# A change to a kernel

A Trainium2 kernel in raw Bass for eight cores. Each change is traced through the code before it is run; then its result is given, and at the end why.

## The inputs

The reference program's inputs, by name, type and shape, before any split over the cores:

~~~text
x: float32 [128, 32, 512]
itok_B_0_15: int32 [128]
itok_B_3_7: int32 [128]
itok_B_2_6: int32 [128]
itok_B_0_7: int32 [128]
itok_B_2182_4065: int32 [128]
_lenS: int32 [128]
L0_cond_weights: float32 [16, 32, 32]
L1_cond_A: float32 [8, 512, 16]
L1_cond_B: float32 [8, 16, 512]
L2_cond_W_gate: float32 [1376, 512]
L2_cond_W_up: float32 [1376, 512]
L2_cond_W_down: float32 [512, 1376]
L2_cond_A_gate: float32 [1, 16, 16, 512]
L2_cond_B_gate: float32 [1, 16, 1376, 16]
L2_cond_A_up: float32 [1, 16, 16, 512]
L2_cond_B_up: float32 [1, 16, 1376, 16]
L2_cond_A_down: float32 [1, 16, 16, 1376]
L2_cond_B_down: float32 [1, 16, 512, 16]
L3_cond_W_sess: float32 [8, 32, 64]
L3_cond_b_sess: float32 [8, 64]
L3_cond_W2: float32 [64, 32]
L3_cond_b2: float32 [32]
~~~

## The kernel

This version passes the check below. Parts that the changes do not touch are left out, as marked.

~~~python
import numpy as np
import concourse.bass as bass
import concourse.mybir as mybir
F32, R32, I32 = mybir.dt.float32, mybir.dt.float32r, mybir.dt.int32
ALU, ACT = mybir.AluOpType, mybir.ActivationFunctionType
CORES = 8
BATCH, CH, T = 128, 32, 512
P = 128
NB = BATCH // CORES
NT = NB * CH
G = NT // P
GB = P // CH
Q = 2
QB = NB // Q
QT = NT // Q
KH = T // P
F = 1376
FC = -(-F // P)
RK = 16
NA0, NA1, NA2, NS = 16, 8, 16, 8
HID, SRC = 64, 32
SIDE = P // 2
SCALE2 = 0.5
EARLY = 4
B0 = EARLY * 2 * P
B1 = 2 * F - B0 + T
DEFER = 5
NOW = FC - DEFER
PARTS = [(g, 0, T) for g in range(G - 1)] + [(G - 1, 0, T // 2), (G - 1, T // 2, T // 2)]
LATE = len(PARTS) - 1
DVE_LOW = (2, LATE)
WRAW, WRING, BRING, DRAW, DRING, ARING = 3, 2, 3, 3, 5, 6
WARM = 7
ADRAW = 3
AW = 32
AS = NB * RK // AW
AU = (FC + 1) // 2
AD_FROM, AD_OVER = 2, 2
RANK_LAG = 3
B3_AT = 3
I_C0, I_C3, I_C2, I_C1, I_LEN, I_SEQ, I_S, I_P0, I_P3, I_P2, I_PD, I_CD = 0, 4, 12, 14, 30, 38, 42, 43, 44, 45, 46, 47
I_CA, I_PA = I_CD + AS, I_CD + AS + G
NI = I_PA + G
K_ID, K_CH, K_AD = 0, P, P + 1
NK = P + 2
def width(c):
    return min(P, F - c * P)
def build_program():
    from contextlib import ExitStack
    nc = bass.Bass("TRN2", target_bir_lowering=False)
    def given(name, shape, dt=F32):
        return nc.dram_tensor(name, shape, dt, kind="ExternalInput").ap()
    x = given("x", [NT, T])
    ids = given("ids", [P, NI], I32)
    consts = given("consts", [P, NK])
    mask8_t = given("mask8_t", [P, QT])
    w0t = given("w0t", [NA0 * CH * GB, P])
    b1t = given("b1t", [P, KH * P])
    a1t = given("a1t", [P, T])
    agu_t = given("agu_t", [2 * NA2 * RK, T])
    ad_t = given("ad_t", [NA2 * RK * GB, FC * AW])
    bt0_t = given("bt0_t", [NA2 * RK, B0])
    bt1_t = given("bt1_t", [NA2 * RK, B1])
# ... lines 64 to 69 left out
    out = nc.dram_tensor("out", [NT, T], F32, kind="ExternalOutput").ap()
    ctx = ExitStack()
    with ctx:
        def sb(name, shape, dt):
            return ctx.enter_context(nc.sbuf_tensor(name, shape, dt))
        def sem(name):
            return ctx.enter_context(nc.semaphore(name))
        def sems(name, n):
            return [sem(f"{name}{i}") for i in range(n)]
        def f(ap):
            return ap.bitcast(F32)
        def at(place):
            here = [place]
            def alloc(name, shape, dt):
                n = 4
                for s in shape[1:]:
                    n *= s
                t = nc.alloc_sbuf_tensor_at(name, shape, dt, offset=here[0])
                here[0] += -(-n // 32) * 32
                return t
            return alloc
        kc = sb("kc", [P, NK], F32)
        mask8 = sb("mask8", [P, QT], F32)
        lead = sb("lead", [P, 1], F32)
        identr = sb("identr", [P, P], R32)
        idt = sb("idt", [P, NI], I32)
        idx0, idx3, idx2 = sb("idx0", [P, G], I32), sb("idx3", [P, 2 * G], I32), sb("idx2", [P, Q], I32)
        idxa, idxd = sb("idxa", [P, G], I32), sb("idxd", [P, AS], I32)
        chosen1 = sb("chosen1", [P, NB], F32)
        live = sb("live", [P, 2 * G], F32)
        seqf = sb("seqf", [P, G], F32)
        steps = sb("steps", [P, T], F32)
        b3raw, b3col = sb("b3raw", [NB, P], F32), sb("b3col", [P, 2 * G], F32)
        b2col = sb("b2col", [P, 1], F32)
        w2raw, w2h, w2l = sb("w2raw", [P, 3 * HID], F32), sb("w2h", [P, 3 * HID], R32), sb("w2l", [P, 3 * HID], R32)
        ident = kc[:, K_ID:K_ID + P]
        at_x = nc.sbuf_base
        xth, xtl = sb("xth", [P, KH, NT], R32), sb("xtl", [P, KH, NT], R32)
        place = at(at_x)
# ... lines 109 to 121 left out
        place = at(at_bt0)
# ... lines 123 to 126 left out
        b1raw, b1h, b1l = sb("b1raw", [P, KH * P], F32), sb("b1h", [P, KH * P], R32), sb("b1l", [P, KH * P], R32)
        a1raw, a1h, a1l = sb("a1raw", [P, T], F32), sb("a1h", [P, T], R32), sb("a1l", [P, T], R32)
        place = at(at_l1)
        w3raw, bdl = place("w3raw", [P, 2 * G, P], F32), place("bdl", [P, G, T], R32)
        at_w0 = nc.sbuf_base
        bdh = sb("bdh", [P, G, T], R32)
        place = at(at_w0)
        w0raw, w0i = place("w0raw", [P, G, P], F32), place("w0i", [P, G, P], F32)
        at_bt1 = nc.sbuf_base
        btraw1 = sb("btraw1", [P, Q, B1], F32)
        agt = at(at_bt1)("agt", [P, G, KH * P], F32)
        at_act = nc.sbuf_base
        actr = sb("actr", [P, ARING, 2, NT], R32)
        acth, actl = actr[:, :, 0, :], actr[:, :, 1, :]
        xraw = at(at_act)("xraw", [P, G, T], F32)
        place = at(at_act)
        x2full = place("x2full", [P, KH, NT], F32)
        tgm = place("tgm", [P, 2, NT], F32)
        adraw = at(at_act + ADRAW * 2 * NT * 4)("adraw", [P, AS, FC * AW], F32)
        assert AS * FC * AW <= (ARING - ADRAW) * 2 * NT
        at_wd = nc.sbuf_base
        wdh, wdl = sb("wdh", [P, DRING, T], R32), sb("wdl", [P, DRING, T], R32)
        aguraw = at(at_wd)("aguraw", [P, G, T], F32)
        at_wgu = nc.sbuf_base
        wgraw = sb("wgraw", [P, WRAW, 2 * KH * P], F32)
        wgh, wgl = sb("wgh", [P, WRING, 2 * KH * P], R32), sb("wgl", [P, WRING, 2 * KH * P], R32)
        bth, btl = sb("bth", [P, BRING, Q, 2 * P], R32), sb("btl", [P, BRING, Q, 2 * P], R32)
        place = at(at_wgu)
# ... lines 155 to 158 left out
        xp = ctx.enter_context(nc.psum_tensor("xp", [P, G, T], F32))
        turn = [ctx.enter_context(nc.psum_tensor(f"turn{i}", [P, 512], F32)) for i in range(3)]
        rank = ctx.enter_context(nc.psum_tensor("rank", [P, 512], F32))
        def x3_sums(n):
            g, a, w = PARTS[n]
            return xp[:, 0, 0:w] if n == LATE else xp[:, g, a:a + w]
        def x3_kept(n):
            return x3f[:, n, :] if n < G - 1 else x3_sums(n)
        def steps_of(n):
            _, a, w = PARTS[n]
            return slice(a, a + w)
        def hidden(n, h):
            if n < G - 1:
                return [[turn[0], turn[1]], [turn[2], rank]][n % 2][h][:]
            w = PARTS[n][2]
            return (rank if n == LATE else turn[2])[:, h * w:(h + 1) * w]
        def mlp_out(n):
            if n < G - 1:
                return hidden(n, 0)
            w = PARTS[n][2]
            return turn[2][:, 0:w] if n == LATE else xp[:, 1, 0:w]
        def second_low(n):
            return (s_gl_dve, DVE_LOW.index(n) + 1) if n in DVE_LOW else (s_gl[1], n + 1 - len([i for i in DVE_LOW if i < n]))
        def before(n):
            return min(n - 2, 1)
        d_ids, d_consts, d_small, d_mask = sem("d_ids"), sem("d_consts"), sem("d_small"), sem("d_mask")
        d_x, d_w0 = sems("d_x", G), sems("d_w0", G)
        d_b1, d_a1 = sem("d_b1"), sem("d_a1")
        d_agu = sems("d_agu", G)
        d_ad, d_bt0, d_bt1, d_w3, d_b3 = (sem(f"d_{n}") for n in ("ad", "bt0", "bt1", "w3", "b3"))
        d_wgu, d_wd = sems("d_wgu", WRAW), sems("d_wd", DRAW)
        d_out = sems("d_out", 2)
        s_warm, s_idx, s_cols, s_steps, s_identr = sem("s_warm"), sem("s_idx"), sem("s_cols"), sem("s_steps"), sem("s_identr")
        s_w0i, s_zero, s_x2f = sem("s_w0i"), sem("s_zero"), sem("s_x2f")
        s_l1wh, s_b1l, s_a1l = sem("s_l1wh"), sem("s_b1l"), sem("s_a1l")
        s_l0, s_x1h, s_x1l, s_x2h, s_x2l = (sem(f"s_{n}") for n in ("l0", "x1h", "x1l", "x2h", "x2l"))
        s_l1a, s_l1b = sem("s_l1a"), sem("s_l1b")
        s_t1m, s_t1h, s_t1l = sem("s_t1m"), sem("s_t1h"), sem("s_t1l")
        s_agut, s_agt = sem("s_agut"), sem("s_agt")
# ... lines 198 to 211 left out
        TURNS = ([("agu", 0), ("t1", 1), ("agu", 1), ("agu", 2), ("agu", 3)]
                 + [(n, c) for c in range(B3_AT + 1) for n in ("gate", "up")]
                 + [("b3", 0)] + [(n, c) for c in range(B3_AT + 1, FC) for n in ("gate", "up")])
        def bank(what):
            return turn[TURNS.index(what) % 3]
        def bank_free(eng, what):
            i = TURNS.index(what)
            if i < 3:
                return
            n, u = TURNS[i - 3]
            eng.wait_ge({"t1": s_t1m, "agu": s_agt, "b3": s_b3c, "gate": s_sil, "up": s_mul}[n], u + 1)
        def side(odd):
            return slice(odd * SIDE, (odd + 1) * SIDE)
        def tokens(ap, odd):
            return ap.rearrange("p (q o n) -> p q o n", o=2, n=P)[:, :, odd, :]
        def half(ap, q):
            return ap[:, :, q * QT:(q + 1) * QT]
        def xp_half(q):
            return xp[:, 2 * q:2 * q + 2, :].rearrange("p b (k n) -> p (b k) n", k=2)
        def t1_bank(q):
            return bank(("t1", q)) if q else rank
        def cols(q):
            return slice(q * QT, (q + 1) * QT)
        def wgu_cols(c):
            return slice(2 * KH * P * c, 2 * KH * P * c + 2 * KH * width(c))
        def raw_b(c):
            m = 2 * width(c)
            return btraw0[:, :, 2 * P * c:2 * P * c + m] if c < EARLY else btraw1[:, :, 2 * P * c - B0:2 * P * c - B0 + m]
        def ad_chunks(u):
            return 2 * u, min(FC, 2 * u + 2)
        def ad_at(c):
            turn_of = c - AD_FROM
            return range(AU * turn_of // AD_OVER, AU * (turn_of + 1) // AD_OVER) if 0 <= turn_of < AD_OVER else range(0)
        def ad_piece(ap, u):
            a, z = ad_chunks(u)
            return ap[:, a:z, :]
        def b_arrived(eng, c):
            eng.wait_ge(*((d_bt0, 16 * Q) if c < EARLY else (d_bt1, 16 * Q)))
        block = ctx.enter_context(nc.Block())
        @block.sync
        def _(sp):
            sp.dma_start(idt[:], ids).then_inc(d_ids, 16)
            def load_x(g):
                sp.dma_start(xraw[:, g, :], x[g * P:(g + 1) * P, :]).then_inc(d_x[g], 16)
            sp.dma_start(kc[:], consts).then_inc(d_consts, 16)
            load_x(0)
            load_x(1)
            sp.dma_start(b1raw[:], b1t).then_inc(d_b1, 16)
            sp.wait_ge(d_x[0], 16)
            load_x(2)
            sp.wait_ge(d_w0[0], 16)
            load_x(3)
            def load_wgu(c):
                if c >= WRAW:
                    sp.wait_ge(s_wgl, c - WRAW + 1)
                sp.dma_start(wgraw[:, c % WRAW, 0:2 * KH * width(c)], wgu_t[:, wgu_cols(c)]).then_inc(d_wgu[c % WRAW], 16)
            def load_wd(c):
                if c >= DRAW:
                    sp.wait_ge(s_wdl, c - DRAW + 1)
                sp.dma_start(wdraw[0:width(c), c % DRAW, :], wd_t[c * P:c * P + width(c), :]).then_inc(d_wd[c % DRAW], 16)
            sp.wait_ge(d_w0[1], 16)
            sp.dma_start(a1raw[:], a1t).then_inc(d_a1, 16)
            sp.wait_ge(d_agu[1], 16)
            load_wgu(0)
            sp.dma_start(mask8[:], mask8_t).then_inc(d_mask, 16)
            sp.wait_ge(d_bt0, 16 * Q)
            load_wgu(1)
            load_wd(0)
            for dst, src in ((w2raw, w2t), (b2col, b2t)):
                sp.dma_start(dst[:], src).then_inc(d_small, 16)
            for c in range(1, FC):
                if c + 1 < FC:
                    load_wgu(c + 1)
                load_wd(c)
            for n, (g, _, _) in enumerate(PARTS):
                sp.wait_ge(*((s_f2, n + 1) if n < G - 1 else (s_f2_last, n - G + 2)))
                sp.dma_start(out[g * P:(g + 1) * P, steps_of(n)], fo[:, g % 2, steps_of(n)]).then_inc(d_out[g % 2], 16)
            for i, done in enumerate(d_out):
                sp.wait_ge(done, 16 * len([g for g, _, _ in PARTS if g % 2 == i]))
        @block.gpsimd
        def _(pool):
            def gather(dst, table, idx, col, done, rows=P):
                nc.gpsimd.indirect_dma_start(
                    dst, None, table, bass.IndirectOffsetOnAxis(idx[0:rows, col:col + 1], 0)).then_inc(done, 16)
            nc.gpsimd.iota(steps[:], pattern=[[1, T]], base=0, channel_multiplier=0,
                           allow_small_or_imprecise_dtypes=True).then_inc(s_steps, 1)
            pool.wait_ge(s_idx, 1)
            for g in range(G):
                gather(w0raw[:, g, :], w0t, idx0, g, d_w0[g])
            pool.wait_ge(s_idx, 5)
            for g in range(G):
                gather(aguraw[:, g, :], agu_t, idxa, g, d_agu[g])
            def low(dst, src, high, s):
                nc.gpsimd.tensor_tensor(dst, src, f(high), ALU.subtract).then_inc(s, 1)
            def b_low(c):
                pool.wait_ge(s_bth, c + 1)
                m = 2 * width(c)
                low(btl[:, c % BRING, :, 0:m], raw_b(c), bth[:, c % BRING, :, 0:m], s_btl)
            def act_low(c):
                pool.wait_ge(s_acth, c + 1)
                m = width(c)
                low(actl[0:m, c % ARING, :], actf[0:m, c % 2, :], acth[0:m, c % ARING, :], s_actl)
            for q in range(Q):
                gather(btraw0[:, q, :], bt0_t, idx2, q, d_bt0)
            def ad_gathers(a, z):
                for b in range(a, z):
                    gather(adraw[:, b, :], ad_t, idxd, b, d_ad)
            pool.wait_ge(s_l1b, Q)
            ad_gathers(0, 2)
            b_low(0)
# ... lines 322 to 340 left out
            def gelu_low(n):
                g, t = PARTS[n][0], steps_of(n)
                pool.wait_ge(s_gh[1], n + 1)
                if n >= 2:
                    pool.wait_ge(s_o, before(n) + 1)
                low(gl[:, g % 2, 1, t], graw[:, g % 2, 1, t], gh[:, g % 2, 1, t], second_low(n)[0])
            def residual(n):
                pool.wait_ge(s_f1, n + 1)
                nc.gpsimd.tensor_tensor(fo[:, n % 2, :], x3_kept(n), fo[:, n % 2, :], ALU.add).then_inc(s_f2, 1)
# ... lines 350 to 356 left out
        def _(act):
            def copy(dst, src, s):
                nc.scalar.activation(dst, src, ACT.Copy).then_inc(s, 1)
            def w_high(c):
                act.wait_ge(d_wgu[c % WRAW], 16 * (c // WRAW + 1))
                if c >= WRING:
                    act.wait_ge(s_up, c - WRING + 1)
                m = 2 * KH * width(c)
                copy(wgh[:, c % WRING, 0:m], wgraw[:, c % WRAW, 0:m], s_wgh)
            def b_high(c):
                b_arrived(act, c)
                if c >= BRING:
                    act.wait_ge(s_up, c - BRING + 1)
                m = 2 * width(c)
                copy(bth[:, c % BRING, :, 0:m], raw_b(c), s_bth)
# ... lines 372 to 378 left out
            def silu(c):
                act.wait_ge(s_gate, c + 1)
                if c >= 2:
                    act.wait_ge(s_mul, c - 1)
                nc.scalar.activation(sil[0:width(c), c % 2, :], bank(("gate", c))[0:width(c), :], ACT.Silu).then_inc(s_sil, 1)
# ... lines 384 to 390 left out
            def x1_high(q):
                act.wait_ge(s_l0, 2 * q + 2)
                copy(half(xth, q), xp_half(q), s_x1h)
            def t1_high(q):
                act.wait_ge(s_t1m, q + 1)
                copy(t1h[:, cols(q)], tm[:, cols(q)], s_t1h)
            def x2_high(q):
                act.wait_ge(s_l1b, q + 1)
                copy(half(xth, q), xp_half(q), s_x2h)
            def x2_full(q):
                act.wait_ge(s_l1b, q + 1)
                copy(half(x2full, q), xp_half(q), s_x2f)
            def agu_copy(g):
                act.wait_ge(s_agut, g + 1)
                copy(agt[:, g, :], bank(("agu", g))[:], s_agt)
            def ad_high(u):
                if u == 0:
                    act.wait_ge(s_adt, AS)
                copy(ad_piece(adh, u), ad_piece(adt, u), s_adh)
            def tg_high(w):
                act.wait_ge(s_tgm, 2 * (w + 1))
                copy(tgu_h[:, w, :], tgm[:, w, :], s_tgh)
            act.wait_ge(s_warm, 1)
            nc.scalar.activation(lead[:], tm[:, 0:1], ACT.Copy)
            act.wait_ge(d_b1, 16)
            copy(b1h[:], b1raw[:], s_l1wh)
            act.wait_ge(d_consts, 16)
            copy(identr[:], ident, s_identr)
            x1_high(0)
            x1_high(1)
            act.wait_ge(d_a1, 16)
            copy(a1h[:], a1raw[:], s_l1wh)
            t1_high(0)
            agu_copy(0)
# ... lines 425 to 505 left out
        def _(dve):
            def low(dst, src, high, s):
                nc.vector.tensor_tensor(dst, src, f(high), ALU.subtract).then_inc(s, 1)
            def w_low(c):
                dve.wait_ge(s_wgh, c + 1)
                m = 2 * KH * width(c)
                low(wgl[:, c % WRING, 0:m], wgraw[:, c % WRAW, 0:m], wgh[:, c % WRING, 0:m], s_wgl)
            def wd_low(c):
                dve.wait_ge(s_wdh, c + 1)
                m = width(c)
                low(wdl[0:m, c % DRING, :], wdraw[0:m, c % DRAW, :], wdh[0:m, c % DRING, :], s_wdl)
            def mul(c):
                dve.wait_ge(s_sil, c + 1)
                dve.wait_ge(s_up, c + 1)
                if c >= 2:
                    dve.wait_ge(s_actl, c - 1)
                m = width(c)
                nc.vector.tensor_tensor(actf[0:m, c % 2, :], bank(("up", c))[0:m, :], sil[0:m, c % 2, :], ALU.mult).then_inc(s_mul, 1)
            def w0_plus(g):
                dve.wait_ge(d_w0[g], 16)
                nc.vector.tensor_tensor(w0i[:, g, :], w0raw[:, g, :], ident, ALU.add).then_inc(s_w0i, 1)
            def x1_low(q):
                dve.wait_ge(s_x1h, q + 1)
                low(half(xtl, q), xp_half(q), half(xth, q), s_x1l)
            def t1_mask(q):
                dve.wait_ge(s_l1a, q + 1)
                nc.vector.tensor_tensor(
                    tm[:, cols(q)].rearrange("p (b c) -> p b c", c=CH), t1_bank(q)[:, 0:QT].rearrange("p (b c) -> p b c", c=CH),
                    chosen1[:, q * QB:(q + 1) * QB].unsqueeze(2).broadcast_to([P, QB, CH]), ALU.mult).then_inc(s_t1m, 1)
            def t1_low(q):
                dve.wait_ge(s_t1h, q + 1)
                low(t1l[:, cols(q)], tm[:, cols(q)], t1h[:, cols(q)], s_t1l)
            def x2_low(q):
                dve.wait_ge(s_x2h, q + 1)
                low(half(xtl, q), xp_half(q), half(xth, q), s_x2l)
            def ad_turn(b):
                nc.vector.transpose(adt[:, :, b * AW:(b + 1) * AW], adraw[:, b, :].rearrange("p (c s) -> p c s", s=AW)).then_inc(s_adt, 1)
            def ad_low(u):
                dve.wait_ge(s_adh, u + 1)
                low(ad_piece(adl, u), ad_piece(adt, u), ad_piece(adh, u), s_adl)
            def tg_mask(w):
                if w == 0:
                    dve.wait_ge(s_l2a, 1)
                    dve.wait_ge(s_zero, 1)
                    dve.wait_ge(d_mask, 16)
                for odd in range(2):
                    src = odd ^ w
                    nc.vector.scalar_tensor_tensor(
                        out=tokens(tgm[side(odd), w, :], odd), in0=tokens(rank[side(src)], odd), scalar=SCALE2,
                        in1=mask8[side(src), src * P:src * P + P].unsqueeze(1).broadcast_to([SIDE, Q, P]),
                        op0=ALU.mult, op1=ALU.mult).then_inc(s_tgm, 1)
            def tg_low(w):
                dve.wait_ge(s_tgh, w + 1)
                low(tgu_l[:, w, :], tgm[:, w, :], tgu_h[:, w, :], s_tgl)
            def const(k):
                return kc[:, k:k + 1]
            nc.vector.memset(tm[:], 0.0).then_inc(s_warm, 1)
            dve.wait_ge(d_ids, 16)
            for dst, o, n, k, per in ((idx0, I_C0, G, I_P0, CH * GB), (idx2, I_C2, Q, I_P2, RK), (idx3, I_C3, 2 * G, I_P3, CH * 2),
                                       (idxd, I_CD, AS, I_PD, RK * GB)):
                nc.vector.scalar_tensor_tensor(out=dst[:], in0=idt[:, o:o + n], scalar=float(per),
                                               in1=idt[:, k:k + 1].broadcast_to([P, n]), op0=ALU.mult, op1=ALU.add).then_inc(s_idx, 1)
            nc.vector.scalar_tensor_tensor(out=idxa[:], in0=idt[:, I_CA:I_CA + G], scalar=float(RK),
                                           in1=idt[:, I_PA:I_PA + G], op0=ALU.mult, op1=ALU.add).then_inc(s_idx, 1)
            dve.wait_ge(d_consts, 16)
            nc.vector.tensor_scalar(chosen1[:], idt[:, I_C1:I_C1 + NB], const(K_AD), None, ALU.is_equal).then_inc(s_cols, 1)
            nc.vector.tensor_scalar(live[:], idt[:, I_LEN:I_LEN + 2 * G], const(K_CH), None, ALU.is_gt).then_inc(s_cols, 1)
            nc.vector.tensor_copy(seqf[:], idt[:, I_SEQ:I_SEQ + G]).then_inc(s_cols, 1)
            nc.vector.memset(tgm[:], 0.0).then_inc(s_zero, 1)
            w0_plus(0)
            w0_plus(1)
            dve.wait_ge(s_l1wh, 1)
            low(b1l[:], b1raw[:], b1h[:], s_b1l)
            w0_plus(2)
            w0_plus(3)
            x1_low(0)
            x1_low(1)
            dve.wait_ge(s_cols, 3)
# ... lines 584 to 633 left out
            def td_mask(odd):
                nc.vector.scalar_tensor_tensor(
                    out=tokens(tm[side(odd)], odd), in0=tokens(rank[side(odd)], odd), scalar=SCALE2,
                    in1=mask8[side(odd), odd * P:odd * P + P].unsqueeze(1).broadcast_to([SIDE, Q, P]),
                    op0=ALU.mult, op1=ALU.mult).then_inc(s_tdm, 1)
            def td_low(odd):
                dve.wait_ge(s_tdh, odd + 1)
                low(tokens(td[side(1 - odd)], odd), tokens(tm[side(odd)], odd), tokens(td[side(odd)], odd), s_tdl)
# ... lines 642 to 645 left out
            def x3_keep(n):
                dve.wait_ge(s_x3, n + 1)
                nc.vector.tensor_copy(x3_kept(n), x3_sums(n)).then_inc(s_x3f, 1)
# ... lines 649 to 662 left out
            def gelu_low(n, sides=(0,)):
                g, t = PARTS[n][0], steps_of(n)
                for h in sides:
                    dve.wait_ge(s_gh[h], n + 1)
                    low(gl[:, g % 2, h, t], graw[:, g % 2, h, t], gh[:, g % 2, h, t], second_low(n)[0] if h else s_gl[0])
# ... lines 668 to 675 left out
            def residual(n):
                g, t = PARTS[n][0], steps_of(n)
                dve.wait_ge(s_f1, n + 1)
                nc.vector.tensor_tensor(fo[:, g % 2, t], x3_kept(n), fo[:, g % 2, t], ALU.add).then_inc(s_f2_last, 1)
# ... lines 680 to 705 left out
        def _(pe):
            def mm(dst, stat, mov, start, stop):
                return nc.tensor.matmul(dst, stat, mov, start=start, stop=stop, skip_group_check=True)
            def passes(dst, sh, sl, mh, ml, first, last):
                mm(dst, sh, mh, first, False)
                mm(dst, sl, mh, False, False)
                return mm(dst, sh, ml, False, last)
            def tr(dst, src, n):
                return nc.tensor.transpose(dst, src, ident[0:n, 0:n])
            def chunk(ap, k):
                return ap[:, k * P:(k + 1) * P]
            def high_passes(dst, sh, sl, mh, first):
                mm(dst, sh, mh, first, False)
                return mm(dst, sl, mh, False, False)
            def layer0(g):
                q = g // 2
                pe.wait_ge(d_x[g], 16)
                pe.wait_ge(s_w0i, g + 1)
                for k in range(KH):
                    last = mm(xp_half(q)[:, k, g % 2 * P:(g % 2 + 1) * P], chunk(xraw[:, g], k), w0i[:, g, :],
                              g % 2 == 0 and k % 2 == 0, False)
                last.then_inc(s_l0, 1)
            def layer1_a(q):
                if q == 0:
                    pe.wait_ge(s_b1l, 1)
                else:
                    bank_free(pe, ("t1", q))
                pe.wait_ge(s_x1h, q + 1)
                for k in range(KH):
                    high_passes(t1_bank(q)[:, 0:QT], chunk(b1h, k), chunk(b1l, k), half(xth, q)[:, k], k == 0)
                pe.wait_ge(s_x1l, q + 1)
                for k in range(KH):
                    last = mm(t1_bank(q)[:, 0:QT], chunk(b1h, k), half(xtl, q)[:, k], False, k == KH - 1)
                last.then_inc(s_l1a, 1)
            def layer1_b(q):
# ... lines 741 to 746 left out
                for k in range(KH):
                    last = mm(xp_half(q)[:, k], chunk(a1h, k), t1l[:, cols(q)], False, True)
                last.then_inc(s_l1b, 1)
            def turn_agu(g):
                pe.wait_ge(d_agu[g], 16)
                bank_free(pe, ("agu", g))
                for k in range(KH):
                    last = tr(chunk(bank(("agu", g)), k), aguraw[:, g, k * P:(k + 1) * P], P)
                last.then_inc(s_agut, 1)
            def rank_gu(g):
                if g == 0:
                    pe.wait_ge(s_t1m, 1)
                pe.wait_ge(s_agt, g + 1)
                pe.wait_ge(s_x2f, g // 2 + 1)
                for k in range(KH):
                    last = mm(chunk(rank, g), chunk(agt[:, g], k), x2full[:, k, g * P:(g + 1) * P], k == 0, k == KH - 1)
                if g == G - 1:
                    last.then_inc(s_l2a, 1)
            def turn_x2(g):
                pe.wait_ge(s_x2l, g // 2 + 1)
                for k in range(KH):
                    nc.tensor.matmul(chunk(xp[:, g], k), x2full[:, k, g * P:(g + 1) * P], ident, start=k == 0, stop=False,
                                     is_transpose=True, skip_group_check=True)
            def gate_up(c):
                m = width(c)
                for w, (name, done) in enumerate((("gate", s_gate), ("up", s_up))):
                    pe.wait_ge(s_wgl, c + 1)
                    bank_free(pe, (name, c))
                    dst = bank((name, c))[0:m, :]
                    for k in range(KH):
                        o = (w * KH + k) * m
                        passes(dst, wgh[:, c % WRING, o:o + m], wgl[:, c % WRING, o:o + m], xth[:, k], xtl[:, k], k == 0, False)
                    if c == 0:
                        pe.wait_ge(s_tgl, w + 1)
                    pe.wait_ge(s_btl, c + 1)
                    for q in range(Q):
                        t, b = slice(q * QT, (q + 1) * QT), slice(w * m, (w + 1) * m)
                        last = passes(dst[:, t], bth[:, c % BRING, q, b], btl[:, c % BRING, q, b],
                                      tgu_h[:, w, t], tgu_l[:, w, t], False, True)
                    last.then_inc(done, 1)
            def down(c, g, dst=None, of=slice(0, T)):
                m, i = width(c), c % ARING
                t = slice(g * P, (g + 1) * P)
                return passes(xp[:, g, of] if dst is None else dst, acth[0:m, i, t], actl[0:m, i, t],
                              wdh[0:m, c % DRING, of], wdl[0:m, c % DRING, of], False, False)
# ... lines 792 to 802 left out
            def parts_ready(c):
                pe.wait_ge(s_actl, c + 1)
                pe.wait_ge(s_wdl, c + 1)
            def down_now(c):
                parts_ready(c)
                for g in range(G):
                    down(c, g)
# ... lines 810 to 827 left out
            def layer3_b(n):
# ... lines 829 to 835 left out
                for h in range(2):
# ... lines 837 to 840 left out
                    last = mm(mlp_out(n), w2h[:, o:o + P], gl[:, g % 2, h, t], False, h == 1)
                last.then_inc(s_o, 1)
            pe.wait_ge(s_warm, 1)
            for _ in range(WARM):
                mm(rank[:, 0:QT], tm[:, 0:P], tm[:, 0:QT], True, True)
            pe.wait_ge(d_consts, 16)
            for g in range(G):
                layer0(g)
            layer1_a(0)
            turn_agu(0)
            layer1_a(1)
            turn_agu(1)
            layer1_b(0)
# ... lines 854 to 878 left out
            def downs(g, chunks):
                for c in chunks:
                    down(NOW + c, g)
            def downs_half(n, chunks):
                for c in chunks:
                    down(NOW + c, G - 1, x3_sums(n), steps_of(n))
# ... lines 885 to 912 left out
    return nc
def tables(a):
    f = lambda name: np.asarray(a[name], dtype=np.float32)
    w0 = np.zeros((NA0, CH, GB, GB, CH), np.float32)
    for j in range(GB):
        w0[:, :, j, j, :] = f("L0_cond_weights")
    w3 = np.zeros((NS, CH, 2, 2, HID), np.float32)
    for j in range(2):
        w3[:, :, j, j, :] = f("L3_cond_W_sess")
    w2 = np.zeros((P, 3 * HID), np.float32)
    for j in range(2):
        w2[HID * j:HID * j + HID, HID + SRC * j:HID + SRC * j + SRC] = f("L3_cond_W2")
    rows = lambda t: t.reshape(NA2 * RK, -1)
    turned = lambda t: t.transpose(0, 2, 1)
    bg, bu = rows(turned(f("L2_cond_B_gate")[0])), rows(turned(f("L2_cond_B_up")[0]))
    wg, wu = (f(n).T.reshape(KH, P, F).transpose(1, 0, 2) for n in ("L2_cond_W_gate", "L2_cond_W_up"))
    cut = [slice(c * P, c * P + width(c)) for c in range(FC)]
    bt = np.concatenate([t[:, s] for s in cut for t in (bg, bu)], 1)
    wgu = np.concatenate([t[:, :, s].reshape(P, -1) for s in cut for t in (wg, wu)], 1)
    ad = np.zeros((NA2, RK, FC * P), np.float32)
    ad[:, :, 0:F] = f("L2_cond_A_down")[0]
    consts = np.zeros((P, NK), np.float32)
    p = np.arange(P)
    consts[:, K_ID:K_ID + P] = np.eye(P)
    consts[:, K_CH] = p % CH
    consts[:, K_AD] = p // RK
    c = np.ascontiguousarray
    return {
        "consts": consts,
        "mask8_t": ((p[:, None] // RK) == (np.arange(QT)[None, :] // CH)).astype(np.float32),
        "w0t": c(w0.reshape(-1, P)),
        "b1t": c(f("L1_cond_B").reshape(NA1 * RK, KH, P).transpose(2, 1, 0).reshape(P, KH * P)),
        "a1t": c(turned(f("L1_cond_A")).reshape(NA1 * RK, T)),
        "agu_t": c(np.concatenate([rows(f("L2_cond_A_gate")[0]), rows(f("L2_cond_A_up")[0])], 0)),
        "ad_t": c(ad.reshape(NA2, RK, FC, GB, AW).transpose(0, 1, 3, 2, 4).reshape(NA2 * RK * GB, FC * AW)),
        "bt0_t": c(bt[:, 0:B0]),
        "bt1_t": c(np.concatenate([bt[:, B0:], rows(turned(f("L2_cond_B_down")[0]))], 1)),
        "wgu_t": c(wgu),
        "wd_t": c(f("L2_cond_W_down").T),
        "w3t": c(w3.reshape(-1, P)),
        "b3t": c(np.concatenate([f("L3_cond_b_sess")] * 2, 1)),
        "w2t": w2,
        "b2t": c(np.tile(f("L3_cond_b2"), GB).reshape(P, 1)),
    }
def integers(a, core):
    own = lambda name: np.asarray(a[name], dtype=np.int32)[core * NB:(core + 1) * NB]
    by_group = lambda v: np.repeat(v.reshape(G, GB), CH, 1).T
    by_side = lambda v: np.tile(np.repeat(v.reshape(2 * G, 2), CH, 1), (1, 2)).T
    ids = np.zeros((P, NI), np.int32)
    ids[:, I_C0:I_C0 + G] = by_group(own("itok_B_0_15"))
    ids[:, I_C3:I_C3 + 2 * G] = by_side(own("itok_B_0_7"))
    ids[:, I_C2:I_C2 + Q] = np.repeat(own("itok_B_2_6").reshape(Q, QB), RK, 1).T
    ids[:, I_C1:I_C1 + NB] = own("itok_B_3_7")[None, :]
    ids[:, I_LEN:I_LEN + 2 * G] = by_side(own("_lenS"))
    ids[:, I_SEQ:I_SEQ + G] = by_group(own("itok_B_2182_4065"))
    ids[0:NB, I_S] = own("itok_B_0_7")
    p = np.arange(P)
    ids[:, I_CD:I_CD + AS] = own("itok_B_2_6").reshape(AS, 2).T[p % AW // RK]
    ids[:, I_PD] = p % RK * GB + p // AW
    ids[:, I_CA:I_CA + G] = np.tile(np.repeat(own("itok_B_2_6").reshape(G, GB), RK, 1), (1, 2)).T
    ids[:, I_PA:I_PA + G] = (p % RK)[:, None] + NA2 * RK * ((p // SIDE)[:, None] ^ (np.arange(G) % 2)[None, :])
    ids[:, I_P0], ids[:, I_P3], ids[:, I_P2] = (p % CH) * GB + p // CH, (p % CH) * 2 + (p % SIDE) // CH, p % RK
    return ids
def kernel(**inputs):
    from concourse.bass_utils import run_bass_kernel_spmd
    nc = build_program()
    shared = tables(inputs)
    x = np.asarray(inputs["x"], dtype=np.float32).reshape(CORES, NT, T)
    maps = [dict(shared, x=np.ascontiguousarray(x[i]), ids=integers(inputs, i)) for i in range(CORES)]
    res = run_bass_kernel_spmd(nc, maps, core_ids=list(range(CORES)))
    return np.stack([res.results[i]["out"] for i in range(CORES)]).reshape(BATCH, CH, T)
~~~

## The check

Each version is built for the chip and then run in the instruction-level simulator with its race detector on. The run must end, and the outputs must be finite and agree with the reference within bounds. A version can fail by a data race, a semaphore race, a deadlock, NaN or inf, wrong values, a read of memory that it has not written, or a refusal by the build. The simulator fills memory that was never written with NaN and refuses most reads of bytes that still belong to an earlier tile.

## Change 1, to the kernel above

~~~diff
--- before.py
+++ after.py
@@ -30,19 +30,20 @@
 LATE = len(PARTS) - 1
 DVE_LOW = (2, LATE)
 WRAW, WRING, BRING, DRAW, DRING, ARING = 3, 2, 3, 3, 5, 6
-WARM = 7
+WARM = 5
 ADRAW = 3
+POOL_PICK = (1, 3)
 AW = 32
 AS = NB * RK // AW
 AU = (FC + 1) // 2
 AD_FROM, AD_OVER = 2, 2
 RANK_LAG = 3
 B3_AT = 3
-I_C0, I_C3, I_C2, I_C1, I_LEN, I_SEQ, I_S, I_P0, I_P3, I_P2, I_PD, I_CD = 0, 4, 12, 14, 30, 38, 42, 43, 44, 45, 46, 47
-I_CA, I_PA = I_CD + AS, I_CD + AS + G
-NI = I_PA + G
-K_ID, K_CH, K_AD = 0, P, P + 1
-NK = P + 2
+I_C0, I_C3, I_C2, I_C1, I_LEN, I_SEQ, I_S, I_P3, I_P2, I_PD, I_CD = 0, 4, 12, 14, 30, 38, 42, 43, 44, 45, 46
+I_KIND = I_CD + AS
+NI = I_KIND + NA0
+K_CH, K_AD, K_UNIT = 0, 1, 2
+NK = K_UNIT + CH
 def width(c):
     return min(P, F - c * P)
 def build_program():
@@ -50,14 +51,14 @@
     nc = bass.Bass("TRN2", target_bir_lowering=False)
     def given(name, shape, dt=F32):
         return nc.dram_tensor(name, shape, dt, kind="ExternalInput").ap()
-    x = given("x", [NT, T])
-    ids = given("ids", [P, NI], I32)
-    consts = given("consts", [P, NK])
+    x = given("x", [P, G * T])
+    ids = given("ids", [P, NI + NK], I32)
+    eye = given("eye", [P, P])
     mask8_t = given("mask8_t", [P, QT])
-    w0t = given("w0t", [NA0 * CH * GB, P])
+    w0t = given("w0t", [P, CH * NA0])
     b1t = given("b1t", [P, KH * P])
     a1t = given("a1t", [P, T])
-    agu_t = given("agu_t", [2 * NA2 * RK, T])
+    agu_t = given("agu_t", [NA2 * RK, 2 * T])
     ad_t = given("ad_t", [NA2 * RK * GB, FC * AW])
     bt0_t = given("bt0_t", [NA2 * RK, B0])
     bt1_t = given("bt1_t", [NA2 * RK, B1])
@@ -88,13 +89,12 @@
                 here[0] += -(-n // 32) * 32
                 return t
             return alloc
-        kc = sb("kc", [P, NK], F32)
+        ident = sb("ident", [P, P], F32)
         mask8 = sb("mask8", [P, QT], F32)
         lead = sb("lead", [P, 1], F32)
         identr = sb("identr", [P, P], R32)
-        idt = sb("idt", [P, NI], I32)
-        idx0, idx3, idx2 = sb("idx0", [P, G], I32), sb("idx3", [P, 2 * G], I32), sb("idx2", [P, Q], I32)
-        idxa, idxd = sb("idxa", [P, G], I32), sb("idxd", [P, AS], I32)
+        idt = sb("idt", [P, NI + NK], I32)
+        idx3, idx2, idxd = sb("idx3", [P, 2 * G], I32), sb("idx2", [P, Q], I32), sb("idxd", [P, AS], I32)
         chosen1 = sb("chosen1", [P, NB], F32)
         live = sb("live", [P, 2 * G], F32)
         seqf = sb("seqf", [P, G], F32)
@@ -102,7 +102,7 @@
         b3raw, b3col = sb("b3raw", [NB, P], F32), sb("b3col", [P, 2 * G], F32)
         b2col = sb("b2col", [P, 1], F32)
         w2raw, w2h, w2l = sb("w2raw", [P, 3 * HID], F32), sb("w2h", [P, 3 * HID], R32), sb("w2l", [P, 3 * HID], R32)
-        ident = kc[:, K_ID:K_ID + P]
+        kc = idt[:, NI:NI + NK].bitcast(F32)
         at_x = nc.sbuf_base
         xth, xtl = sb("xth", [P, KH, NT], R32), sb("xtl", [P, KH, NT], R32)
         place = at(at_x)
@@ -131,10 +131,11 @@
         at_w0 = nc.sbuf_base
         bdh = sb("bdh", [P, G, T], R32)
         place = at(at_w0)
-        w0raw, w0i = place("w0raw", [P, G, P], F32), place("w0i", [P, G, P], F32)
+        w0raw, w0i = place("w0raw", [P, CH, NA0], F32), place("w0i", [P, G, P], F32)
+        chosen0, w0sel = place("chosen0", [P, G, NA0], F32), place("w0sel", [P, G, CH], F32)
         at_bt1 = nc.sbuf_base
         btraw1 = sb("btraw1", [P, Q, B1], F32)
-        agt = at(at_bt1)("agt", [P, G, KH * P], F32)
+        agt = at(at_bt1)("agt", [P, Q, 2 * KH, 2, SIDE], F32)
         at_act = nc.sbuf_base
         actr = sb("actr", [P, ARING, 2, NT], R32)
         acth, actl = actr[:, :, 0, :], actr[:, :, 1, :]
@@ -143,10 +144,11 @@
         x2full = place("x2full", [P, KH, NT], F32)
         tgm = place("tgm", [P, 2, NT], F32)
         adraw = at(at_act + ADRAW * 2 * NT * 4)("adraw", [P, AS, FC * AW], F32)
+        w0pick = at(at_act + ADRAW * 2 * NT * 4)("w0pick", [P, G, CH, NA0], F32)
         assert AS * FC * AW <= (ARING - ADRAW) * 2 * NT
         at_wd = nc.sbuf_base
         wdh, wdl = sb("wdh", [P, DRING, T], R32), sb("wdl", [P, DRING, T], R32)
-        aguraw = at(at_wd)("aguraw", [P, G, T], F32)
+        aguraw = at(at_wd)("aguraw", [P, Q, 2 * T], F32)
         at_wgu = nc.sbuf_base
         wgraw = sb("wgraw", [P, WRAW, 2 * KH * P], F32)
         wgh, wgl = sb("wgh", [P, WRING, 2 * KH * P], R32), sb("wgl", [P, WRING, 2 * KH * P], R32)
@@ -182,13 +184,15 @@
         def before(n):
             return min(n - 2, 1)
         d_ids, d_consts, d_small, d_mask = sem("d_ids"), sem("d_consts"), sem("d_small"), sem("d_mask")
-        d_x, d_w0 = sems("d_x", G), sems("d_w0", G)
+        d_x, d_w0 = sems("d_x", Q), sem("d_w0")
         d_b1, d_a1 = sem("d_b1"), sem("d_a1")
-        d_agu = sems("d_agu", G)
+        d_agu = sems("d_agu", Q)
         d_ad, d_bt0, d_bt1, d_w3, d_b3 = (sem(f"d_{n}") for n in ("ad", "bt0", "bt1", "w3", "b3"))
         d_wgu, d_wd = sems("d_wgu", WRAW), sems("d_wd", DRAW)
         d_out = sems("d_out", 2)
         s_warm, s_idx, s_cols, s_steps, s_identr = sem("s_warm"), sem("s_idx"), sem("s_cols"), sem("s_steps"), sem("s_identr")
+        s_chosen0, s_summed = sem("s_chosen0"), sem("s_summed")
+        s_pick_pool, s_pick_dve = sem("s_pick_pool"), sem("s_pick_dve")
         s_w0i, s_zero, s_x2f = sem("s_w0i"), sem("s_zero"), sem("s_x2f")
         s_l1wh, s_b1l, s_a1l = sem("s_l1wh"), sem("s_b1l"), sem("s_a1l")
         s_l0, s_x1h, s_x1l, s_x2h, s_x2l = (sem(f"s_{n}") for n in ("l0", "x1h", "x1l", "x2h", "x2l"))
@@ -247,20 +251,21 @@
             return ap[:, a:z, :]
         def b_arrived(eng, c):
             eng.wait_ge(*((d_bt0, 16 * Q) if c < EARLY else (d_bt1, 16 * Q)))
+        def pick_w0(engine, g):
+            return engine.tensor_tensor(w0pick[:, g], w0raw[:], chosen0[:, g, :].unsqueeze(1).broadcast_to([P, CH, NA0]), ALU.mult)
         block = ctx.enter_context(nc.Block())
         @block.sync
         def _(sp):
             sp.dma_start(idt[:], ids).then_inc(d_ids, 16)
-            def load_x(g):
-                sp.dma_start(xraw[:, g, :], x[g * P:(g + 1) * P, :]).then_inc(d_x[g], 16)
-            sp.dma_start(kc[:], consts).then_inc(d_consts, 16)
+            def load_x(q):
+                sp.dma_start(xraw[:, 2 * q:2 * q + 2, :].rearrange("p g t -> p (g t)"),
+                             x[:, 2 * q * T:(2 * q + 2) * T]).then_inc(d_x[q], 16)
+            sp.dma_start(w0raw[:].rearrange("p d k -> p (d k)"), w0t).then_inc(d_w0, 16)
             load_x(0)
+            sp.dma_start(b1raw[:], b1t).then_inc(d_b1, 16)
             load_x(1)
-            sp.dma_start(b1raw[:], b1t).then_inc(d_b1, 16)
-            sp.wait_ge(d_x[0], 16)
-            load_x(2)
-            sp.wait_ge(d_w0[0], 16)
-            load_x(3)
+            sp.dma_start(ident[:], eye).then_inc(d_consts, 16)
+            sp.dma_start(a1raw[:], a1t).then_inc(d_a1, 16)
             def load_wgu(c):
                 if c >= WRAW:
                     sp.wait_ge(s_wgl, c - WRAW + 1)
@@ -269,9 +274,7 @@
                 if c >= DRAW:
                     sp.wait_ge(s_wdl, c - DRAW + 1)
                 sp.dma_start(wdraw[0:width(c), c % DRAW, :], wd_t[c * P:c * P + width(c), :]).then_inc(d_wd[c % DRAW], 16)
-            sp.wait_ge(d_w0[1], 16)
-            sp.dma_start(a1raw[:], a1t).then_inc(d_a1, 16)
-            sp.wait_ge(d_agu[1], 16)
+            sp.wait_ge(d_agu[0], 16)
             load_wgu(0)
             sp.dma_start(mask8[:], mask8_t).then_inc(d_mask, 16)
             sp.wait_ge(d_bt0, 16 * Q)
@@ -295,12 +298,14 @@
                     dst, None, table, bass.IndirectOffsetOnAxis(idx[0:rows, col:col + 1], 0)).then_inc(done, 16)
             nc.gpsimd.iota(steps[:], pattern=[[1, T]], base=0, channel_multiplier=0,
                            allow_small_or_imprecise_dtypes=True).then_inc(s_steps, 1)
+            pool.wait_ge(d_w0, 16)
+            pool.wait_ge(s_chosen0, 1)
+            for g in POOL_PICK:
+                pick_w0(nc.gpsimd, g).then_inc(s_pick_pool, 1)
             pool.wait_ge(s_idx, 1)
-            for g in range(G):
-                gather(w0raw[:, g, :], w0t, idx0, g, d_w0[g])
-            pool.wait_ge(s_idx, 5)
-            for g in range(G):
-                gather(aguraw[:, g, :], agu_t, idxa, g, d_agu[g])
+            pool.wait_ge(d_x[1], 16)
+            for q in range(Q):
+                gather(aguraw[:, q, :], agu_t, idx2, q, d_agu[q])
             def low(dst, src, high, s):
                 nc.gpsimd.tensor_tensor(dst, src, f(high), ALU.subtract).then_inc(s, 1)
             def b_low(c):
@@ -313,6 +318,7 @@
                 low(actl[0:m, c % ARING, :], actf[0:m, c % 2, :], acth[0:m, c % ARING, :], s_actl)
             for q in range(Q):
                 gather(btraw0[:, q, :], bt0_t, idx2, q, d_bt0)
+            pool.wait_ge(s_idx, 3)
             def ad_gathers(a, z):
                 for b in range(a, z):
                     gather(adraw[:, b, :], ad_t, idxd, b, d_ad)
@@ -400,9 +406,9 @@
             def x2_full(q):
                 act.wait_ge(s_l1b, q + 1)
                 copy(half(x2full, q), xp_half(q), s_x2f)
-            def agu_copy(g):
-                act.wait_ge(s_agut, g + 1)
-                copy(agt[:, g, :], bank(("agu", g))[:], s_agt)
+            def agu_copy(i):
+                act.wait_ge(s_agut, i + 1)
+                copy(agt[:, i // 2, :, i % 2, :], bank(("agu", i))[:].rearrange("p (k n) -> p k n", n=SIDE), s_agt)
             def ad_high(u):
                 if u == 0:
                     act.wait_ge(s_adt, AS)
@@ -414,10 +420,10 @@
             nc.scalar.activation(lead[:], tm[:, 0:1], ACT.Copy)
             act.wait_ge(d_b1, 16)
             copy(b1h[:], b1raw[:], s_l1wh)
-            act.wait_ge(d_consts, 16)
-            copy(identr[:], ident, s_identr)
             x1_high(0)
             x1_high(1)
+            act.wait_ge(d_consts, 16)
+            copy(identr[:], ident[:], s_identr)
             act.wait_ge(d_a1, 16)
             copy(a1h[:], a1raw[:], s_l1wh)
             t1_high(0)
@@ -521,9 +527,15 @@
                     dve.wait_ge(s_actl, c - 1)
                 m = width(c)
                 nc.vector.tensor_tensor(actf[0:m, c % 2, :], bank(("up", c))[0:m, :], sil[0:m, c % 2, :], ALU.mult).then_inc(s_mul, 1)
+            def w0_sum(g):
+                dve.wait_ge(s_pick_pool if g in POOL_PICK else s_pick_dve, g // 2 + 1)
+                nc.vector.tensor_reduce(w0sel[:, g, :], w0pick[:, g], axis=mybir.AxisListType.X, op=ALU.add).then_inc(s_summed, 1)
             def w0_plus(g):
-                dve.wait_ge(d_w0[g], 16)
-                nc.vector.tensor_tensor(w0i[:, g, :], w0raw[:, g, :], ident, ALU.add).then_inc(s_w0i, 1)
+                dve.wait_ge(s_summed, g + 1)
+                for j in range(GB):
+                    own = slice(j * CH, (j + 1) * CH)
+                    last = nc.vector.tensor_tensor(w0i[own, g, own], w0sel[own, g, :], kc[own, K_UNIT:NK], ALU.add)
+                last.then_inc(s_w0i, 1)
             def x1_low(q):
                 dve.wait_ge(s_x1h, q + 1)
                 low(half(xtl, q), xp_half(q), half(xth, q), s_x1l)
@@ -549,10 +561,9 @@
                     dve.wait_ge(s_zero, 1)
                     dve.wait_ge(d_mask, 16)
                 for odd in range(2):
-                    src = odd ^ w
                     nc.vector.scalar_tensor_tensor(
-                        out=tokens(tgm[side(odd), w, :], odd), in0=tokens(rank[side(src)], odd), scalar=SCALE2,
-                        in1=mask8[side(src), src * P:src * P + P].unsqueeze(1).broadcast_to([SIDE, Q, P]),
+                        out=tokens(tgm[side(odd), w, :], odd), in0=tokens(rank[side(w)], odd), scalar=SCALE2,
+                        in1=mask8[side(w), w * P:w * P + P].unsqueeze(1).broadcast_to([SIDE, Q, P]),
                         op0=ALU.mult, op1=ALU.mult).then_inc(s_tgm, 1)
             def tg_low(w):
                 dve.wait_ge(s_tgh, w + 1)
@@ -560,24 +571,34 @@
             def const(k):
                 return kc[:, k:k + 1]
             nc.vector.memset(tm[:], 0.0).then_inc(s_warm, 1)
+            nc.vector.memset(w0i[:], 0.0)
             dve.wait_ge(d_ids, 16)
-            for dst, o, n, k, per in ((idx0, I_C0, G, I_P0, CH * GB), (idx2, I_C2, Q, I_P2, RK), (idx3, I_C3, 2 * G, I_P3, CH * 2),
-                                       (idxd, I_CD, AS, I_PD, RK * GB)):
+            nc.vector.tensor_tensor(chosen0[:], idt[:, I_C0:I_C0 + G].unsqueeze(2).broadcast_to([P, G, NA0]),
+                                    idt[:, I_KIND:I_KIND + NA0].unsqueeze(1).broadcast_to([P, G, NA0]), ALU.is_equal).then_inc(s_chosen0, 1)
+            def indices(dst, o, n, k, per):
                 nc.vector.scalar_tensor_tensor(out=dst[:], in0=idt[:, o:o + n], scalar=float(per),
                                                in1=idt[:, k:k + 1].broadcast_to([P, n]), op0=ALU.mult, op1=ALU.add).then_inc(s_idx, 1)
-            nc.vector.scalar_tensor_tensor(out=idxa[:], in0=idt[:, I_CA:I_CA + G], scalar=float(RK),
-                                           in1=idt[:, I_PA:I_PA + G], op0=ALU.mult, op1=ALU.add).then_inc(s_idx, 1)
-            dve.wait_ge(d_consts, 16)
+            indices(idx2, I_C2, Q, I_P2, RK)
+            dve.wait_ge(d_w0, 16)
+            dve.wait_ge(s_chosen0, 1)
+            pick_w0(nc.vector, 0).then_inc(s_pick_dve, 1)
+            w0_sum(0)
+            w0_plus(0)
+            w0_sum(1)
+            pick_w0(nc.vector, 2).then_inc(s_pick_dve, 1)
+            w0_plus(1)
+            w0_sum(2)
+            w0_sum(3)
+            w0_plus(2)
+            w0_plus(3)
+            indices(idx3, I_C3, 2 * G, I_P3, CH * 2)
+            indices(idxd, I_CD, AS, I_PD, RK * GB)
             nc.vector.tensor_scalar(chosen1[:], idt[:, I_C1:I_C1 + NB], const(K_AD), None, ALU.is_equal).then_inc(s_cols, 1)
             nc.vector.tensor_scalar(live[:], idt[:, I_LEN:I_LEN + 2 * G], const(K_CH), None, ALU.is_gt).then_inc(s_cols, 1)
             nc.vector.tensor_copy(seqf[:], idt[:, I_SEQ:I_SEQ + G]).then_inc(s_cols, 1)
             nc.vector.memset(tgm[:], 0.0).then_inc(s_zero, 1)
-            w0_plus(0)
-            w0_plus(1)
             dve.wait_ge(s_l1wh, 1)
             low(b1l[:], b1raw[:], b1h[:], s_b1l)
-            w0_plus(2)
-            w0_plus(3)
             x1_low(0)
             x1_low(1)
             dve.wait_ge(s_cols, 3)
@@ -719,7 +740,7 @@
                 return mm(dst, sl, mh, False, False)
             def layer0(g):
                 q = g // 2
-                pe.wait_ge(d_x[g], 16)
+                pe.wait_ge(d_x[q], 16)
                 pe.wait_ge(s_w0i, g + 1)
                 for k in range(KH):
                     last = mm(xp_half(q)[:, k, g % 2 * P:(g % 2 + 1) * P], chunk(xraw[:, g], k), w0i[:, g, :],
@@ -747,25 +768,25 @@
                 for k in range(KH):
                     last = mm(xp_half(q)[:, k], chunk(a1h, k), t1l[:, cols(q)], False, True)
                 last.then_inc(s_l1b, 1)
-            def turn_agu(g):
-                pe.wait_ge(d_agu[g], 16)
-                bank_free(pe, ("agu", g))
+            def turn_agu(i):
+                pe.wait_ge(d_agu[i // 2], 16)
+                bank_free(pe, ("agu", i))
                 for k in range(KH):
-                    last = tr(chunk(bank(("agu", g)), k), aguraw[:, g, k * P:(k + 1) * P], P)
+                    last = tr(chunk(bank(("agu", i)), k), chunk(aguraw[:, i // 2], i % 2 * KH + k), P)
                 last.then_inc(s_agut, 1)
             def rank_gu(g):
                 if g == 0:
                     pe.wait_ge(s_t1m, 1)
-                pe.wait_ge(s_agt, g + 1)
+                pe.wait_ge(s_agt, 2 * (g // 2) + 2)
                 pe.wait_ge(s_x2f, g // 2 + 1)
                 for k in range(KH):
-                    last = mm(chunk(rank, g), chunk(agt[:, g], k), x2full[:, k, g * P:(g + 1) * P], k == 0, k == KH - 1)
+                    last = mm(chunk(rank, g), agt[:, g // 2, 2 * k + g % 2, :, :].rearrange("p w n -> p (w n)"), x2full[:, k, g * P:(g + 1) * P], k == 0, k == KH - 1)
                 if g == G - 1:
                     last.then_inc(s_l2a, 1)
             def turn_x2(g):
                 pe.wait_ge(s_x2l, g // 2 + 1)
                 for k in range(KH):
-                    nc.tensor.matmul(chunk(xp[:, g], k), x2full[:, k, g * P:(g + 1) * P], ident, start=k == 0, stop=False,
+                    nc.tensor.matmul(chunk(xp[:, g], k), x2full[:, k, g * P:(g + 1) * P], ident[:], start=k == 0, stop=False,
                                      is_transpose=True, skip_group_check=True)
             def gate_up(c):
                 m = width(c)
@@ -843,10 +864,10 @@
             pe.wait_ge(s_warm, 1)
             for _ in range(WARM):
                 mm(rank[:, 0:QT], tm[:, 0:P], tm[:, 0:QT], True, True)
-            pe.wait_ge(d_consts, 16)
             for g in range(G):
                 layer0(g)
             layer1_a(0)
+            pe.wait_ge(d_consts, 16)
             turn_agu(0)
             layer1_a(1)
             turn_agu(1)
@@ -913,9 +934,6 @@
     return nc
 def tables(a):
     f = lambda name: np.asarray(a[name], dtype=np.float32)
-    w0 = np.zeros((NA0, CH, GB, GB, CH), np.float32)
-    for j in range(GB):
-        w0[:, :, j, j, :] = f("L0_cond_weights")
     w3 = np.zeros((NS, CH, 2, 2, HID), np.float32)
     for j in range(2):
         w3[:, :, j, j, :] = f("L3_cond_W_sess")
@@ -931,19 +949,15 @@
     wgu = np.concatenate([t[:, :, s].reshape(P, -1) for s in cut for t in (wg, wu)], 1)
     ad = np.zeros((NA2, RK, FC * P), np.float32)
     ad[:, :, 0:F] = f("L2_cond_A_down")[0]
-    consts = np.zeros((P, NK), np.float32)
     p = np.arange(P)
-    consts[:, K_ID:K_ID + P] = np.eye(P)
-    consts[:, K_CH] = p % CH
-    consts[:, K_AD] = p // RK
     c = np.ascontiguousarray
     return {
-        "consts": consts,
+        "eye": np.eye(P, dtype=np.float32),
         "mask8_t": ((p[:, None] // RK) == (np.arange(QT)[None, :] // CH)).astype(np.float32),
-        "w0t": c(w0.reshape(-1, P)),
+        "w0t": c(np.tile(f("L0_cond_weights").transpose(1, 2, 0).reshape(CH, CH * NA0), (GB, 1))),
         "b1t": c(f("L1_cond_B").reshape(NA1 * RK, KH, P).transpose(2, 1, 0).reshape(P, KH * P)),
         "a1t": c(turned(f("L1_cond_A")).reshape(NA1 * RK, T)),
-        "agu_t": c(np.concatenate([rows(f("L2_cond_A_gate")[0]), rows(f("L2_cond_A_up")[0])], 0)),
+        "agu_t": c(np.concatenate([rows(f("L2_cond_A_gate")[0]), rows(f("L2_cond_A_up")[0])], 1)),
         "ad_t": c(ad.reshape(NA2, RK, FC, GB, AW).transpose(0, 1, 3, 2, 4).reshape(NA2 * RK * GB, FC * AW)),
         "bt0_t": c(bt[:, 0:B0]),
         "bt1_t": c(np.concatenate([bt[:, B0:], rows(turned(f("L2_cond_B_down")[0]))], 1)),
@@ -958,7 +972,7 @@
     own = lambda name: np.asarray(a[name], dtype=np.int32)[core * NB:(core + 1) * NB]
     by_group = lambda v: np.repeat(v.reshape(G, GB), CH, 1).T
     by_side = lambda v: np.tile(np.repeat(v.reshape(2 * G, 2), CH, 1), (1, 2)).T
-    ids = np.zeros((P, NI), np.int32)
+    ids = np.zeros((P, NI + NK), np.int32)
     ids[:, I_C0:I_C0 + G] = by_group(own("itok_B_0_15"))
     ids[:, I_C3:I_C3 + 2 * G] = by_side(own("itok_B_0_7"))
     ids[:, I_C2:I_C2 + Q] = np.repeat(own("itok_B_2_6").reshape(Q, QB), RK, 1).T
@@ -969,15 +983,18 @@
     p = np.arange(P)
     ids[:, I_CD:I_CD + AS] = own("itok_B_2_6").reshape(AS, 2).T[p % AW // RK]
     ids[:, I_PD] = p % RK * GB + p // AW
-    ids[:, I_CA:I_CA + G] = np.tile(np.repeat(own("itok_B_2_6").reshape(G, GB), RK, 1), (1, 2)).T
-    ids[:, I_PA:I_PA + G] = (p % RK)[:, None] + NA2 * RK * ((p // SIDE)[:, None] ^ (np.arange(G) % 2)[None, :])
-    ids[:, I_P0], ids[:, I_P3], ids[:, I_P2] = (p % CH) * GB + p // CH, (p % CH) * 2 + (p % SIDE) // CH, p % RK
+    ids[:, I_KIND:I_KIND + NA0] = np.arange(NA0)[None, :]
+    ids[:, I_P3], ids[:, I_P2] = (p % CH) * 2 + (p % SIDE) // CH, p % RK
+    consts = np.zeros((P, NK), np.float32)
+    consts[:, K_CH], consts[:, K_AD] = p % CH, p // RK
+    consts[:, K_UNIT:] = (p % CH)[:, None] == np.arange(CH)[None, :]
+    ids[:, NI:] = consts.view(np.int32)
     return ids
 def kernel(**inputs):
     from concourse.bass_utils import run_bass_kernel_spmd
     nc = build_program()
     shared = tables(inputs)
-    x = np.asarray(inputs["x"], dtype=np.float32).reshape(CORES, NT, T)
+    x = np.asarray(inputs["x"], dtype=np.float32).reshape(CORES, G, P, T).transpose(0, 2, 1, 3).reshape(CORES, P, G * T)
     maps = [dict(shared, x=np.ascontiguousarray(x[i]), ids=integers(inputs, i)) for i in range(CORES)]
     res = run_bass_kernel_spmd(nc, maps, core_ids=list(range(CORES)))
     return np.stack([res.results[i]["out"] for i in range(CORES)]).reshape(BATCH, CH, T)
~~~

### Trace

1. Hunks in diff order.
- Constants: WARM goes 7 to 5, POOL_PICK=(1,3) is new, `ids` columns are renumbered with I_KIND added, and K_UNIT replaces K_ID.
- Inputs: x becomes [P, G*T], ids gains NK columns, eye replaces consts, w0t becomes [P, CH*NA0], and agu_t becomes [256, 1024].
- SBUF: `ident` becomes a tensor and `kc` a bitcast view of idt. idx0 and idxa go. w0raw and agt are reshaped, chosen0, w0sel and w0pick are added, and aguraw is [P,Q,2T].
- Semaphores: d_x and d_agu have 2 each and d_w0 is single. s_chosen0, s_summed, s_pick_pool and s_pick_dve are new.
- SP: the load order changes and several pacing waits go.
- Pool: two picks replace the w0 gathers, and two agu gathers replace four. Waits on d_x[1] and s_idx 3 are added.
- ACT: agu_copy is reshaped and the identr copy moves later.
- DVE: memset w0i, chosen0, picks, sums, the diagonal adds, and a new source side in tg_mask.
- PE: layer0 waits, the d_consts wait moved, turn_agu and rank_gu.
- Host: tables, ids and the x layout.

2. Overlay bytes. `w0pick` starts at at_act + 3*2*512*4 = 12288 and holds 4*32*16*4 = 8192 bytes. xraw covers 0..8192, x2full 0..8192 and tgm 8192..12288, so none meets it. adraw starts at the same 12288. Its gathers follow `pool.wait_ge(s_l1b, Q)`. That comes after layer 0 on PE, which waits `s_w0i` up to 4, and each w0_plus waits `s_summed`. All picks and sums are therefore finished before adraw lands.

3. The at_w0 region: w0raw 32*16*4 = 2048, w0i 2048, chosen0 4*16*4 = 256, w0sel 4*32*4 = 512, total 4864 against bdh's 8192. agt is 2*8*2*64*4 = 8192, its old size, and aguraw is 2*1024*4 = 8192, also the old size. idt has NI = 46+8+16 = 70 plus NK = 34, so 416 bytes where it had 252 (256 padded). kc's 544 becomes ident's 512, and two 32-byte index tensors go. Growth is 64 bytes per partition.

4. Does anything read kc or ident too early? kc comes with idt, and DVE runs `dve.wait_ge(d_ids, 16)` before every const and the K_UNIT read. ident is read by ACT for identr after `act.wait_ge(d_consts, 16)`. On PE its first printed use is turn_agu(0), after `pe.wait_ge(d_consts, 16)`. layer0 and layer1_a do not use it. On the host, `consts.view(np.int32)` keeps 34 columns of raw float bits, and the bitcast restores them. No read comes ahead of its data.

5. The pick chain. chosen0 is int32 is_equal into fp32 of shape [P,4,16], in0 repeated over kinds and in1 over groups. Pool waits d_w0 16 and s_chosen0 1, then writes w0pick[:,1] and w0pick[:,3], s_pick_pool reaching 2. DVE waits both too, then picks 0 and 2. `g // 2 + 1` gives g=0: dve 1; g=1: pool 1; g=2: dve 2; g=3: pool 2. Before w0_sum(2), pick 2 has been issued on the same engine. Pool waits for nothing issued after chosen0 on DVE, so no cycle forms. All operands are in SBUF, which Pool may read. The reduction runs over the innermost 16, leaving [P,32] to match w0sel[:, g, :].

6. w0_plus. The question is whether the unsignalled memset of w0i and the three unsignalled adds can be seen unfinished. `nc.vector.memset(w0i[:], 0.0)` precedes chosen0 and w0_sum(0). w0_plus(0) waits s_summed 1, which w0_sum(0) raises on completion. The Trainium skill's page "PSUM — Partial Sum Buffer" calls the VectorE queue strict FIFO, and its DRAIN section says a next op does not start until the pipe empties, though that alone does not make data visible. Here a semaphore wait stands between memset and adds. The adds for j=0,1,2 precede j=3, whose completion raises s_w0i, and their destinations are disjoint. Their inputs w0sel[own] and kc[own] start at 0, 32, 64 or 96 together, so the quadrant hang described in "VectorE: DVE Perf Modes" has no instruction A. Off-diagonal blocks remain the memset's zeros.

7. w0 values. The old row was kind*128 + c*4 + j for p = j*32+c, giving W[kind,c,d] in block j. The new w0t at partition j*32+c holds [d,k] = W[k,c,d]. The product with the one-hot and the sum leave W[kind,c,d] exactly. K_UNIT adds 1 where p%32 == d, the same diagonal as the identity. The result is the same w0i.

8. x. The host gives [P,G,T] flattened, and load_x(0) takes columns 0..1023 for groups 0,1 while load_x(1) takes 1024..2047. layer0(g) waits `d_x[q]` with q = g//2. Group 3 waits d_x[1]. The data agree.

9. Indices. s_idx is now idx2=1, idx3=2, idxd=3, all from DVE. Pool waits 1 before the agu and bt0 gathers (idx2) and 3 before the ad gathers; later Pool code is behind 3. idx2 is kind*16+r, at most 255, and agu_t has 256 rows. SP waits d_agu[0], which needs only idx2, the picks and x. That chain never waits on SP's later loads.

10. agu layout. Turn i transposes aguraw[:, i//2] columns (i%2*4+k)*128. i=0: q 0 gate; i=1: q 0 up; i=3: q 1 up, columns 512..1023. The bank holds 4 chunks of 128 (8 batches x 16), seen as 8 pieces of 64: piece 2k+h. ACT stores them at agt[:, q, 2k+h, w, :]. rank_gu(3) takes agt[:, 1, 2k+1], 128 contiguous values, gate then up, for batches 12..15. That is group 3. The needed copies number 2*(3//2)+2 = 4, and there are four.

11. tg_mask. The old odd groups had gate and up swapped across sides; now gate is always on side 0 and up on side 1, so source side(w) is right. For w=0, odd=1: in0 rank[0:64], in1 mask8[0:64, 0:128], output tgm[64:128, 0] in odd token blocks. mask8 on side w with columns w*128 gives the local batch match. bth's rows 64..127 are batches 4..7 of the half, the odd group. Output partitions fit. td_mask still reads rank by its own side, filled by down_rank, whose lines are left out.

12. Could the stronger s_agt wait deadlock? rank_gu(0) now needs copy 1. turn_agu(1) is printed before layer1_b(0), and bank ("agu",1) is turn 2, free at once. rank_gu(2) needs turn_agu(3), which waits s_t1m 2 only. The order of turn_agu(3) against rank_gu(2) is in left-out PE lines, so it stays open. TURNS and the count of four are kept, and the bank sequence agu0, t1, agu1, agu2, agu3 is turn 0,1,2,0,1 with no conflict.

13. Moved waits. The SP waits removed on d_x, d_w0[0], d_w0[1] and d_agu[1] precede loads into a1raw, xraw and wgraw, whose bytes no printed line uses earlier. ACT's s_l1wh still counts b1h=1, a1h=2. DVE issues b1_low after the picks, and nothing ahead of it waits for layer 1. WARM only shortens the dummy products into rank.

14. Weighing: no fault follows from the printed lines. The riskiest new accesses are PE's read of w0i, filled by a memset and unsignalled adds, closed by `last.then_inc(s_w0i, 1)` behind `dve.wait_ge(s_summed, g + 1)`, and rank_gu's paired wait, whose order is partly unprinted. The forecast is a pass, with the residual risk on a deadlock in the unprinted PE order or on a strict race rule for the unsignalled adds.

Verdict before the run: it passes the check (chance of passing: 82 in 100).

### Result

The version passed the check. It also gave the right result on a Trainium2 chip.

## Why change 1 passed

A near version failed with a data race:

~~~text
RaceCondition: Single-core race (core 0)
READ(chosen0_54) without proper synchronization with prior op WRITE(chosen0_54) which is DVE instruction #3, but this READ is only synchronized with DVE instructions through #0.
Prior Instruction I-532 : DVE TensorTensor out=[dt.float32@chosen0_54_set:[[64, 128], [1, 64]]] in=[dt.int32@idt_set:[[104, 128], [1, 4], [0, 16]], dt.int32@idt_set+54:[[104, 128], [0, 4], [1, 16]]] op=AluOpType.is_equal  update:S[s_chosen0]++1
Current Instruction I-535 : DVE TensorTensor out=[dt.float32@w0pick_61_set:[[2048, 128], [1, 512]]] in=[dt.float32@w0raw_52_set:[[512, 128], [1, 512]], dt.float32@chosen0_54_set:[[64, 128], [0, 32], [1, 16]]] op=AluOpType.mult 
~~~

From that version to this one (the hunks that bear on the fault; 2 others are left out):

~~~diff
--- before.py
+++ after.py
@@ -528,8 +529,8 @@
                 nc.vector.tensor_tensor(actf[0:m, c % 2, :], bank(("up", c))[0:m, :], sil[0:m, c % 2, :], ALU.mult).then_inc(s_mul, 1)
             def w0_sum(g):
-                if g in POOL_PICK:
-                    dve.wait_ge(s_picked, POOL_PICK.index(g) + 1)
-                nc.vector.tensor_reduce(w0sel[:, g, :], w0pick[:, g], axis=mybir.AxisListType.X, op=ALU.add)
+                dve.wait_ge(s_pick_pool if g in POOL_PICK else s_pick_dve, g // 2 + 1)
+                nc.vector.tensor_reduce(w0sel[:, g, :], w0pick[:, g], axis=mybir.AxisListType.X, op=ALU.add).then_inc(s_summed, 1)
             def w0_plus(g):
+                dve.wait_ge(s_summed, g + 1)
                 for j in range(GB):
                     own = slice(j * CH, (j + 1) * CH)
@@ -580,9 +581,15 @@
             indices(idx2, I_C2, Q, I_P2, RK)
             dve.wait_ge(d_w0, 16)
-            for g in range(G):
-                if g not in POOL_PICK:
-                    pick_w0(nc.vector, g)
-                w0_sum(g)
-                w0_plus(g)
+            dve.wait_ge(s_chosen0, 1)
+            pick_w0(nc.vector, 0).then_inc(s_pick_dve, 1)
+            w0_sum(0)
+            w0_plus(0)
+            w0_sum(1)
+            pick_w0(nc.vector, 2).then_inc(s_pick_dve, 1)
+            w0_plus(1)
+            w0_sum(2)
+            w0_sum(3)
+            w0_plus(2)
+            w0_plus(3)
             indices(idx3, I_C3, 2 * G, I_P3, CH * 2)
             indices(idxd, I_CD, AS, I_PD, RK * GB)
~~~

The easiest place to break was the chain of dependent DVE instructions: `chosen0`, `pick_w0`, the sum and the diagonal adds. The rule is that issue order on DVE does not make an earlier DVE result visible to the next DVE reader. The message applies it in "this READ is only synchronized with DVE instructions through #0", and the Trainium skill's page "VectorE: DVE Perf Modes" says the DRAIN does not make a same-engine read-after-write safe.

In the near version the `is_equal` write of `chosen0` (I-532) raised `s_chosen0`. DVE waited only `dve.wait_ge(d_w0, 16)`, a DMA count that says nothing about I-532, before the multiply I-535 read `chosen0`. This version adds `dve.wait_ge(s_chosen0, 1)` before `pick_w0(nc.vector, 0)`.

The same edit protects the later links. `w0_sum` waits `s_pick_dve` or `s_pick_pool` at `g // 2 + 1`, and `w0_plus` waits `s_summed` at `g + 1`. The near version had no wait for a DVE pick or for any sum. The message stops at the first pair, so races on those links were not run. The `s_summed` wait also stands between the memset of `w0i` and the adds.

The trace in hindsight. The forecast was right. Step 5 decided it with "DVE waits both too", and step 6 applied the same-engine rule, though to `w0i`; step 14 ranked `w0i` above the `chosen0` read that the message names.
Step 5, "Pool waits for nothing issued after chosen0 on DVE": true of the picks only; Pool next waits `s_idx` 1 and later 3, raised by `indices(...)` after `chosen0`.
Step 6, "its DRAIN section": the PSUM page has none; that section is on the VectorE page.
Step 12, "waits s_t1m 2 only": `turn_agu(3)` also waits `d_agu[1]` at 16.
Steps 12 and 13 leaned on left-out PE order and overlays, and step 11 on `down_rank`. The pass settles the PE-order deadlock doubt and, in the simulator, the unsignalled adds.

To carry over. When a DMA-fed operand is replaced by a chain of DVE instructions, check that a wait that covers its DVE producer, or an explicit drain, stands before each DVE reader, since the wait on the DMA count `d_w0` here did not cover it.
